# A change to a kernel

A Trainium2 kernel in raw Bass. Each change is traced through the code before it is run; then its result is given, and at the end why.

## The inputs

From the reference program:

~~~python
kernel_name = 'mk_cond_resid_d4_seqx_r2_8cd747'
~~~

The reference program's inputs, by name, type and shape:

~~~text
x: float32 [8, 512, 512]
cond_1024: float32 [8, 512]
mask_Bx1x1xS_ff0: float32 [8, 1, 1, 512]
L0_cond_w_W: float32 [1024, 1024]
L0_cond_w_b: float32 [1024]
L0_cond_wx_W: float32 [512, 512]
L0_cond_wx_b: float32 [512]
L0_cond_wh_W: float32 [512, 512]
L0_cond_wh_b: float32 [512]
L1_cond_Wx: float32 [512, 512]
L1_cond_Wh: float32 [512, 512]
L1_cond_b: float32 [512]
L2_cond_Wx: float32 [512, 512]
L2_cond_Wh: float32 [512, 512]
L2_cond_b: float32 [512]
L3_cond_c_attn_w: float32 [512, 1536]
L3_cond_c_attn_b: float32 [1536]
L3_cond_c_proj_w: float32 [512, 512]
L3_cond_c_proj_b: float32 [512]
L3_cond_uk_w: float32 [512, 512]
L3_cond_uk_b: float32 [512]
L3_cond_uv_w: float32 [512, 512]
L3_cond_uv_b: float32 [512]
~~~

## The kernel

This version passes the check below. Parts that the changes do not touch are left out, as marked.

~~~python
from contextlib import ExitStack
import concourse.bass as bass
from concourse import mybir
F32 = mybir.dt.float32
ALU = mybir.AluOpType
ACT = mybir.ActivationFunctionType
AX = mybir.AxisListType
P = 128
B, T, D = 8, 512, 512
KC = D // P
CH = 16
NCH = T // CH
N = CH * B
G0 = 3 * KC
XW = G0 + KC
SLOTS = 2
LAG12 = [CH + 2, 2 * (CH + 2)]
STEPS = T + LAG12[1]
HR = 2 * CH
XR = 4
# ... lines 21 to 25 left out
BIAS_AT = {}
_at = 0
for _name, _n in BIAS_ROWS:
    BIAS_AT[_name] = _at
    _at += _n
NBIAS = _at
def layers_of(n):
    return [l for l in range(2) if 0 <= n - LAG12[l] < T]
# ... lines 34 to 42 left out
def sum_of(n):
    m, t = divmod(n, CH)
    layer = {0: 0, 2: 1, 4: 2}.get(t)
# ... lines 46 to 51 stand in the diff
        out.append(out[-1] + per_step(n))
    return out
# ... lines 54 to 59 left out
def clear_signals(nc, mem):
    nc.all_engine_barrier(sems_to_clear=mem.sem_range)
def columns_of(rows, j):
    return rows.rearrange("p g (q j r) -> p j g q r", q=KC, j=KC)[:, j]
def scan(nc, mem, sems, a):
    s = sems
    X, h0, h12, xw0, xw12, stage = mem.X, mem.h0, mem.h12, mem.xw0, mem.xw12, mem.stage
    n12 = counts(lambda n: int(bool(layers_of(n))))
    nfill = counts(lambda n: len(fills_of(n)))
    nsum = counts(lambda n: int(sum_of(n) is not None))
    summed = {}
    for n in range(STEPS + 1):
# ... lines 72 to 77 stand in the diff
        return h0[:, n // CH % SLOTS, :, n % CH, :]
    def x_chunk(c):
        return X[:, :, :, c * CH:(c + 1) * CH]
    with nc.Block(no_gpsimd_drain=True) as block:
        @block.sync
        def _(sp):
            def load_tile(i):
                b, tc = tiles[i]
                if i >= XR:
                    sp.wait_ge(s.x_turned, i - XR + 1)
                sp.dma_start(mem.xrows[:, i % XR, :], a["x"][b, tc * P:(tc + 1) * P, :]).then_inc(s.x_in[i % XR], 16)
            def load_layer(l):
                for dst, src in ((mem.wx[l], a[f"L{l}_Wx"]), (mem.wh12[:, l - 1, :, :], a[f"L{l}_Wh"])):
                    sp.dma_start(dst[:, :, :], src.rearrange("(k p) n -> p k n", p=P)).then_inc(s.layer_in[l - 1], 16)
            for i in range(len(tiles)):
                load_tile(i)
                if i == XR - 1:
                    load_layer(1)
                if i == 2 * XR - 1:
# ... lines 97 to 106 stand in the diff
                if n:
                    pe.wait_ge(s.h0_new, n)
                state = h0_at(n - 1) if n else mem.h0_first
                for k in range(KC):
                    for j in range(KC):
                        mm = pe.matmul(mem.ps0[32 * j:32 * j + B, 0:2 * P],
# ... lines 113 to 137 left out
            def fills(n):
                if n >= 2 and nfill[n - 1]:
                    pe.wait_ge(s.fill_kept, nfill[n - 1])
                for f, (layer, c, g) in enumerate(fills_of(n)):
# ... lines 142 to 153 left out
                    mm.then_inc(s.fill_done, 1)
            def turn_tile(i):
                pe.wait_ge(s.x_in[i % XR], 16 * (i // XR + 1))
                if i >= 2:
                    pe.wait_ge(s.x_kept, i - 1)
                for k in range(KC):
# ... lines 160 to 165 stand in the diff
                if layers_of(n):
                    main12(n)
                if fills_of(n):
# ... lines 169 to 174 stand in the diff
                act.wait_ge(s.pre12, n12[n] + 1)
                ls = layers_of(n)
# ... lines 177 to 187 left out
            for n in range(STEPS + 1):
                if n and layers_of(n - 1):
                    tanh12(n - 1)
                if n and tile_of(n - 1) is not None:
# ... lines 192 to 194 left out
                    nc.scalar.copy(X[:, :, b, tc * P:(tc + 1) * P],
                                   mem.xps[i % 2][:, :].rearrange("p (k t) -> p k t", k=KC)).then_inc(s.x_kept, 1)
                if n % CH == 3 and n // CH + 1 < NCH:
                    c = n // CH + 1
                    if c * CH >= P:
                        act.wait_ge(s.x_kept, B * (c * CH // P))
                    act.wait_ge(s.fill_done, nfill[n])
                    nc.scalar.copy(mem.first[:, :, :].rearrange("p k (t b) -> p k t b", b=B),
# ... lines 203 to 208 stand in the diff
                ls = layers_of(n)
# ... lines 210 to 214 left out
                turned = mem.tp12[:, 0:2 * apart].rearrange("p (l x) -> p l x", l=2)[:, :, 0:P].rearrange("p l (q c) -> p l q c", q=KC)
                at = [(n - LAG12[l]) for l in range(2)]
# ... lines 217 to 260 left out
            def step0(n):
# ... lines 262 to 286 left out
                nc.vector.tensor_tensor(mem.held0[:, :, :], mem.gates0[:, KC:2 * KC, :],
                                        state, ALU.mult).then_inc(s.held0, 1)
                dve.wait_ge(s.tanh0, n + 1)
                nc.vector.scalar_tensor_tensor(out=mem.fresh0[:, :, :], in0=mem.gates0[:, KC:2 * KC, :],
                                               scalar=1.0, in1=mem.tanh0[:, :, :],
                                               op0=ALU.subtract, op1=ALU.mult).then_inc(s.fresh0, 1)
                dve.wait_ge(s.fresh0, n + 1)
# ... lines 294 to 299 stand in the diff
                if n and fills_of(n - 1):
# ... lines 301 to 303 left out
                if n and n < T and n % CH == 0:
                    dve.wait_ge(s.fill_kept, nfill[n])
                if n and n % CH == LAG12[0] % CH and n12[n]:
# ... lines 307 to 312 stand in the diff
    loads = []
    for k in range(KC):
        rows = slice(k * P, (k + 1) * P)
# ... lines 316 to 318 left out
    for k in range(KC):
        rows = slice(k * P, (k + 1) * P)
# ... lines 321 to 325 left out
    with nc.Block(no_gpsimd_drain=True) as block:
        @block.sync
        def _(sp):
            for q, (b, tc) in enumerate(tiles):
                if q == XR:
                    sp.dma_start(mem.cond_rows[0:B, :], a["cond"]).then_inc(s.small_in, 16)
                    for name, n in BIAS_ROWS:
                        at = BIAS_AT[name]
                        sp.dma_start(mem.bias_rows[at:at + n, :],
                                     a[names[name]].rearrange("(r c) -> r c", c=P)).then_inc(s.small_in, 16)
                if q >= XR:
                    sp.wait_ge(s.x_turned, q - XR + 1)
                sp.dma_start(mem.xrows[:, q % XR, :],
                             a["x"][b, tc * P:(tc + 1) * P, :]).then_inc(s.x_in[q % XR], 16)
        @block.scalar
        def _(act):
            for i, (dst, src) in enumerate(loads):
                act.dma_start(dst, src).then_inc(s.inputs_in if i < FIRST else s.weights_in, 16)
            for q, (b, tc) in enumerate(tiles):
                if q % 2:
                    act.wait_ge(s.x_turned, q + 1)
                    nc.scalar.copy(mem.X[:, :, b, tc * P:(tc + 1) * P],
                                   mem.xps[q % 2][:, :].rearrange("p (k t) -> p k t", k=KC)).then_inc(s.x_kept1, 1)
            act.wait_ge(s.x_kept, len(tiles) // 2)
            act.wait_ge(s.x_kept1, len(tiles) // 2)
            nc.scalar.copy(mem.first[:, :, :].rearrange("p k (t b) -> p k t b", b=B),
                           mem.X[:, :, :, 0:CH].rearrange("p k b t -> p k t b")).then_inc(s.copied, 1)
            act.wait_ge(s.weights_in, 16 * (len(loads) - FIRST))
        @block.gpsimd
        def _(pool):
            nc.gpsimd.memset(mem.ident[:, :], 0.0).then_inc(s.ident, 1)
            pool.wait_ge(s.ident, 1)
            nc.gpsimd.affine_select(out=mem.ident[:, :], in_=mem.ident[:, :], compare_op=ALU.not_equal,
                                    fill=1.0, base=0, pattern=[[-1, P]],
                                    channel_multiplier=1).then_inc(s.ident, 1)
            nc.gpsimd.memset(mem.xw0[:, :, G0 - KC:G0, :, :], 0.0).then_inc(s.zeroed, 1)
# ... lines 362 to 389 left out
        def _(dve):
# ... lines 391 to 406 left out
            for slot in range(SLOTS):
                for g in range(KC):
                    at = BIAS_AT["wh_b"] + g
                    addend = mem.xw0[:, slot, G0 - KC + g, :, :]
                    nc.vector.tensor_scalar(addend, addend, mem.biasT[:, at:at + 1], None, ALU.add)
            for g in range(G0):
                dve.wait_ge(s.fill_done, g + 1)
                at = g if g < 2 * KC else g + KC
                bias = BIAS_AT["w_b"] + g if g < 2 * KC else BIAS_AT["wx_b"] + g - 2 * KC
# ... lines 416 to 435 stand in the diff
ROWS_OF_LAST = {2: [("rows", 0)], 5: [("rows", 1)], 6: [("rows", 2)], 9: [("rows", 3)]}
OF_NEXT = {11: [("v", 0)], 12: [("k", 0)], 13: [("q", 0)], 14: [("v", 1)], 15: [("v", 2)]}
def jobs_of(i):
    u, l = i // PER, i % PER
    jobs = []
    if u and l in OF_LAST:
        jobs += [(u - 1, *job) for job in OF_LAST[l]]
# ... lines 443 to 548 stand in the diff
    for i in range(UNITS):
# ... lines 550 to 557 left out
        u, hg, qc = unit(i)
# ... lines 559 to 563 left out
    with nc.Block(no_gpsimd_drain=True) as block:
        @block.sync
        def _(sp):
            def load_mask(u):
                if u:
                    sp.wait_ge(s.mask_used, u)
# ... lines 570 to 576 stand in the diff
                    load_mask(u + 2)
                for tc in range(QC):
                    if u + 1 < B:
                        sp.wait_ge(s.product_kept, place[u, "proj", tc] + 1)
                    else:
                        sp.wait_ge(s.out_rows, tc + 1)
                    sp.dma_start(out[u, tc * P:(tc + 1) * P, :].rearrange("t (k c) -> t k c", k=KC),
                                 mem.X[:, :, u, tc * P:(tc + 1) * P]).then_inc(s.out_sent, 16)
            sp.wait_ge(s.out_sent, 16 * QC * B)
        @block.tensor
        def _(pe):
# ... lines 588 to 661 left out
            def weigh(v):
# ... lines 663 to 674 left out
                for kc in range(qc + 1):
                    for g in range(HPG):
                        at = HD * (HPG * hg + g)
                        x = g * (qc + 1) + kc
                        mm = pe.matmul(mem.banks[7][HD * g:HD * (g + 1), cols], mem.v[:, u % 2, kc, at:at + HD],
                                       mem.probsT[v % 2][:, x * P:(x + 1) * P], start=False, stop=(kc == qc),
                                       skip_group_check=True)
                mm.then_inc(s.weighed, 1)
# ... lines 683 to 690 stand in the diff
                    scores(i)
                if 2 <= i < UNITS + 2:
                    turn(i - 2, 0, 2)
                jobs = jobs_of(i) if i < UNITS else []
# ... lines 695 to 769 left out
        def _(dve):
# ... lines 771 to 828 left out
            def sums_of(i):
                u, hg, qc = unit(i)
                slot = i % RING
                dve.wait_ge(s.exps_done, HPG * (i + 1))
                nc.vector.scalar_tensor_tensor(out=mem.sums[:, slot, :], in0=mem.extras[:, slot, 0:EXTRAS * HPG:EXTRAS],
                                               scalar=mem.tail_sum[:, u % 2, qc:qc + 1], in1=mem.sums[:, slot, :],
                                               op0=ALU.mult, op1=ALU.add).then_inc(s.sums_full, 1)
# ... lines 836 to 888 stand in the diff
                    scores_of(i)
                    for job in jobs_of(i):
# ... lines 891 to 893 left out
                if i >= 6 and i % QC == 2:
                    hg = i // QC - 1
                    dve.wait_ge(s.weighed, i - 2)
                    dve.wait_ge(s.turn_kept, ended[i - 2])
                    nc.vector.tensor_tensor(mem.attnT[hg // HG % 2][:, hg % HG, :], mem.banks[7][:, :],
# ... lines 899 to 912 stand in the diff
        @block.gpsimd
        def _(pool):
            def image_in(i):
                u, hg, qc = unit(i)
                pool.wait_ge(s.image_kept, i // QC + 1)
                nc.gpsimd.tensor_copy(mem.probs[qc][:, :, 0], image_scores(i // QC)).then_inc(s.image_in, 1)
            def extras_in(i):
                u, hg, qc = unit(i)
                pool.wait_ge(s.exps_done, HPG * (i + 1))
                nc.gpsimd.tensor_copy(mem.extras[:, i % RING, 1:EXTRAS * HPG:EXTRAS], mem.probs[qc][:, :, 0]).then_inc(s.extras_in, 1)
            for i in range(UNITS + 1):
                if i < UNITS and i % QC == QC - 1:
                    image_in(i)
                if i:
                    extras_in(i - 1)
class Signals:
    def __init__(self, sem):
        self.all = []
        def new(name):
            self.all.append(sem(name))
            return self.all[-1]
        self.small_in = new("small_in")
        self.weights_in = new("weights_in")
# ... lines 936 to 939 left out
        self.zeroed = new("zeroed")
        self.ident = new("ident")
        self.x_turned = new("x_turned")
        self.x_kept = new("x_kept")
        self.x_kept1 = new("x_kept1")
        self.h0_new = new("h0_new")
# ... lines 946 to 962 left out
        self.fill_done = new("fill_done")
# ... lines 964 to 971 stand in the diff
        self.image_zero = new("image_zero")
        self.image_kept = new("image_kept")
# ... lines 974 to 988 stand in the diff
        self.scores_done = new("scores_done")
# ... lines 990 to 996 left out
        self.projected = new("projected")
# ... lines 998 to 1003 stand in the diff
        def sb(stack, name, shape):
            return stack.enter_context(nc.sbuf_tensor(name, shape, F32))
        def bank(name):
            return ctx.enter_context(nc.psum_tensor(name, [P, 512], F32))
# ... lines 1008 to 1014 stand in the diff
        mem.xps = banks[6:8]
        mem.X = sb(ctx, "X", [P, KC, B, T])
        mem.ident = sb(ctx, "ident", [P, P])
        mem.biasT = sb(ctx, "biasT", [P, NBIAS])
        mem.condT = sb(ctx, "condT", [P, KC, B])
        mem.banks = banks
        mem.w_qkv = sb(ctx, "w_qkv", [P, KC, 3 * D])
# ... lines 1022 to 1037 stand in the diff
            mem.gates0 = sb(part, "gates0_sb", [P, 2 * KC, B])
            mem.gated0 = sb(part, "gated0_sb", [P, KC, B])
            mem.mem0 = sb(part, "mem0", [P, KC, B])
            mem.tanh0 = sb(part, "tanh0_sb", [P, KC, B])
# ... lines 1042 to 1049 stand in the diff
                setup(nc, mem, sems, a)
# ... lines 1051 to 1099 stand in the diff
           "wh_W": "L0_cond_wh_W", "wh_b": "L0_cond_wh_b", "L1_Wx": "L1_cond_Wx", "L1_Wh": "L1_cond_Wh",
           "L1_b": "L1_cond_b", "L2_Wx": "L2_cond_Wx", "L2_Wh": "L2_cond_Wh", "L2_b": "L2_cond_b",
# ... lines 1102 to 1120 left out
~~~

## The check

Each version is built for the chip and then run in the instruction-level simulator with its race detector on. The run must end, and the outputs must be finite and agree with the reference within bounds. A version can fail by a data race, a semaphore race, a deadlock, NaN or inf, wrong values, a read of memory that it has not written, or a refusal by the build. The simulator fills memory that was never written with NaN and refuses most reads of bytes that still belong to an earlier tile.

## Change 1, to the kernel above

~~~diff
--- before.py
+++ after.py
@@ -46,6 +46,36 @@
     if layer is not None and 0 <= m - 1 - layer < NCH:
         return layer, m - 1 - layer
     return None
+HG = 4
+HPG = 4
+HD = P // HPG
+QC = T // P
+PER = HG * QC
+UNITS = B * PER
+EXTRAS = 2
+FAR = 32
+MASK_OUT = -10000.0
+FAR_UP = 1.0e30
+HIGHEST = 3.0e38
+TRI = [0, 1 + P, 2 + 3 * P, 3 + 6 * P, 3 + 10 * P]
+RING = 3
+MASK_STEP = T + 20
+EARLY_V = [(0, 0), (0, 1), (0, 2), (1, 1), (1, 2)]
+def tail_plan():
+    v = [("v", u, c, k) for u, c in EARLY_V for k in range(KC)]
+    image = [[("turn", 0, 0), ("turn", 0, 1)], [("turn", 0, 2), ("turn", 0, 3)]]
+    image += [[("k", o)] for o in range(KC)]
+    image += [[("turn", 1, 0), ("turn", 1, 1)], [("turn", 1, 2), ("turn", 1, 3)]]
+    image += [[("image", k)] for k in range(KC)]
+    pieces = [[x] for x in v[:8]] + image + [[x] for x in v[8:]]
+    plan = {}
+    for n in range(T + 1, STEPS):
+        plan[n] = pieces.pop(0) if pieces else []
+        if n >= T + LAG12[0] and len(layers_of(n)) == 1 and pieces and pieces[0][0][0] != "k":
+            plan[n] = plan[n] + (pieces.pop(0) if len(pieces) > STEPS - 1 - n else [])
+    assert not pieces
+    return plan
+TAIL = tail_plan()
 def counts(per_step):
     out = [0]
     for n in range(STEPS + 1):
@@ -72,6 +102,9 @@
         if sum_of(n) is not None:
             summed[sum_of(n)] = nsum[n + 1]
     tiles = TILES[EARLY:]
+    last0, last1 = T - CH, T + 2
+    def tail_of(n, kind):
+        return [x for x in TAIL.get(n, []) if x[0] == kind]
     def tile_of(n):
         return n - TILE_STEP if 0 <= n - TILE_STEP < len(tiles) else None
     def h0_at(n):
@@ -97,10 +130,28 @@
                     load_layer(2)
             sp.wait_ge(s.layer_in[0], 32)
             sp.wait_ge(s.layer_in[1], 32)
+            sp.wait_ge(s.x_turned, len(tiles))
+            for q, src in enumerate((a["qkv_b"][2 * D:3 * D], a["proj_b"])):
+                sp.dma_start(mem.bias_tiles[:, q, :], src.partition_broadcast(P)).then_inc(s.bias_in, 16)
+            def load_weights(dst, src, ready):
+                sp.dma_start(dst[:, :, :], src.rearrange("(k p) n -> p k n", p=P)).then_inc(ready, 16)
+            sp.wait_ge(s.fill_done, nfill[last0])
+            load_weights(mem.w_qkv, a["qkv_w"], s.qkv_in)
             sp.wait_ge(s.update_done, T)
-            for dst, src in ((mem.uk_rows, a["uk_w"]), (mem.uv_rows, a["uv_w"]), (mem.w_proj, a["proj_w"]), (mem.w_qkv, a["qkv_w"])):
-                sp.dma_start(dst[:, :, :], src.rearrange("(k p) n -> p k n", p=P)).then_inc(s.weights_in, 16)
-            sp.wait_ge(s.weights_in, 64)
+            load_weights(mem.image_rows[0], a["uk_w"], s.image_in_rows[0])
+            load_weights(mem.image_rows[1], a["uv_w"], s.image_in_rows[1])
+            sp.wait_ge(s.chunk_sum, summed[0, NCH - 1])
+            sp.dma_start(mem.v_rows[:, :], a["uv_b"].partition_broadcast(B)).then_inc(s.image_bias_in, 16)
+            sp.wait_ge(s.fill_done, nfill[last1])
+            sp.dma_start(mem.mask_all[:, :], a["mask"][0, :].partition_broadcast(P)).then_inc(s.mask_in, 16)
+            sp.dma_start(mem.mask_col[:, :], a["mask"][0, :].rearrange("(k p) -> p k", p=P),
+                         allow_slow_non_contiguous=True).then_inc(s.mask_in, 16)
+            sp.wait_ge(s.image_made, 1)
+            load_weights(mem.w_proj, a["proj_w"], s.proj_in)
+            for ready in (s.qkv_in, *s.image_in_rows, s.image_bias_in, s.proj_in):
+                sp.wait_ge(ready, 16)
+            sp.wait_ge(s.bias_in, 32)
+            sp.wait_ge(s.mask_in, 32)
         @block.tensor
         def _(pe):
             def main0(n):
@@ -160,6 +211,50 @@
                     mm = pe.transpose(mem.xps[i % 2][:, k * P:(k + 1) * P],
                                       mem.xrows[:, i % XR, k * P:(k + 1) * P], mem.ident[:, :])
                 mm.then_inc(s.x_turned, 1)
+            def early_v(u, c, k):
+                q = EARLY_V.index((u, c))
+                if k == 0:
+                    pe.wait_ge(s.qkv_in, 16)
+                    pe.wait_ge(s.h0_new, T)
+                    pe.wait_ge(s.chunk_sum, summed[2, (c + 1) * P // CH - 1])
+                    if q >= 2:
+                        pe.wait_ge(s.v_kept, q - 1)
+                mm = pe.matmul(mem.vps[q % 2][:, :], X[:, k, u, c * P:(c + 1) * P], mem.w_qkv[:, k, 2 * D:3 * D],
+                               start=(k == 0), stop=(k == KC - 1))
+                if k == KC - 1:
+                    mm.then_inc(s.v_made, 1)
+            def turn_image(w, k):
+                q = KC * w + k
+                pe.wait_ge(s.image_in_rows[w], 16)
+                pe.wait_ge(s.x_kept, len(tiles))
+                if q >= 2:
+                    pe.wait_ge(s.turn_kept, q - 1)
+                for o in range(KC):
+                    mm = pe.transpose(mem.xps[q % 2][:, o * P:(o + 1) * P],
+                                      mem.image_rows[w][:, o, k * P:(k + 1) * P], mem.ident[:, :])
+                mm.then_inc(s.turned, 1)
+            def image_k(o):
+                pe.wait_ge(s.turn_kept, KC)
+                for k in range(KC):
+                    mm = pe.matmul(mem.kps[:, B * o:B * (o + 1)], mem.image_T[:, k, o * P:(o + 1) * P],
+                                   mem.condT[:, k, :], start=(k == 0), stop=(k == KC - 1))
+                mm.then_inc(s.image_k_made, 1)
+            def image_v(k):
+                pe.wait_ge(s.turn_kept, 2 * KC)
+                mm = pe.matmul(mem.xps[0][0:B, :], mem.condT[:, k, :], mem.image_T[:, k, :],
+                               start=(k == 0), stop=(k == KC - 1))
+                if k == KC - 1:
+                    mm.then_inc(s.image_made, 1)
+            def tail(n):
+                for kind, *what in TAIL.get(n, []):
+                    if kind == "v":
+                        early_v(*what)
+                    elif kind == "turn":
+                        turn_image(*what)
+                    elif kind == "k":
+                        image_k(*what)
+                    else:
+                        image_v(*what)
             for n in range(STEPS):
                 if n < T:
                     main0(n)
@@ -169,6 +264,7 @@
                     fills(n)
                 if tile_of(n) is not None:
                     turn_tile(tile_of(n))
+                tail(n)
         @block.scalar
         def _(act):
             def tanh12(n):
@@ -203,6 +299,12 @@
                                    x_chunk(c).rearrange("p k b t -> p k t b")).then_inc(s.copied, 1)
                 if n < T:
                     gates(n)
+                for _, w, k in tail_of(n - 1, "turn"):
+                    q = KC * w + k
+                    act.wait_ge(s.turned, q + 1)
+                    if w:
+                        act.wait_ge(s.image_k_made, KC)
+                    nc.scalar.copy(mem.image_T[:, k, :], mem.xps[q % 2][:, :]).then_inc(s.turn_kept, 1)
         @block.vector
         def _(dve):
             def pre12(n):
@@ -294,6 +396,8 @@
                 dve.wait_ge(s.held0, n + 1)
                 nc.vector.tensor_tensor(h0_at(n), mem.held0[:, :, :], mem.fresh0[:, :, :],
                                         ALU.subtract).then_inc(s.h0_new, 1)
+            at = BIAS_AT["qkv_b"]
+            nc.vector.tensor_scalar(mem.q_bias[:, :], mem.biasT[:, at:at + HG], -HD ** -0.5, None, ALU.mult)
             for n in range(STEPS + 1):
                 if n and layers_of(n - 1):
                     pre12(n - 1)
@@ -307,6 +411,78 @@
                     dve.wait_ge(s.fill_kept, nfill[n])
                 if n < T:
                     step0(n)
+                for _, u, c, k in tail_of(n - 1, "v"):
+                    if k == KC - 1:
+                        q = EARLY_V.index((u, c))
+                        dve.wait_ge(s.v_made, q + 1)
+                        dve.wait_ge(s.bias_in, 32)
+                        nc.vector.tensor_tensor(mem.v[:, u, c, :], mem.vps[q % 2][:, :], mem.bias_tiles[:, 0, :],
+                                                ALU.add).then_inc(s.v_kept, 1)
+                for _, o in tail_of(n - 1, "k"):
+                    if o == KC - 1:
+                        dve.wait_ge(s.image_k_made, KC)
+                        col = BIAS_AT["uk_b"]
+                        nc.vector.tensor_tensor(mem.k_column[:, :, :], mem.kps[:, 0:HG * B].rearrange("p (h b) -> p h b", b=B),
+                                                mem.biasT[:, col:col + HG].unsqueeze(2).to_broadcast([P, HG, B]),
+                                                ALU.add).then_inc(s.image_k_kept, 1)
+                for _, k in tail_of(n - 1, "image"):
+                    if k == KC - 1:
+                        dve.wait_ge(s.image_made, 1)
+                        dve.wait_ge(s.image_bias_in, 16)
+                        nc.vector.tensor_tensor(mem.v_rows[0:B, :], mem.xps[0][0:B, :], mem.v_rows[0:B, :], ALU.add)
+                if n == MASK_STEP:
+                    dve.wait_ge(s.fill_done, nfill[last1])
+                    nc.vector.memset(mem.tail_sum[:, :, :], 0.0)
+                    nc.vector.memset(mem.neg_later[:, :, QC - 1:QC], HIGHEST)
+                    for qc in range(QC - 1):
+                        nc.vector.memset(mem.addends[:, TRI[qc]:TRI[qc] + 1], 0.0)
+                    masked(nc, mem, s, dve, 0)
+                    dve.wait_ge(s.drop_made, 1)
+                if MASK_STEP < n <= MASK_STEP + QC:
+                    ins = addends(nc, mem, n - MASK_STEP - 1)
+                    if n == MASK_STEP + QC:
+                        ins.then_inc(s.mask_used, 1)
+                if n == MASK_STEP + QC + 1:
+                    hidden_extreme(nc, mem, s, dve, 0)
+        @block.gpsimd
+        def _(pool):
+            nc.gpsimd.memset(mem.k_image[:, :, :, :], 0.0).then_inc(s.image_zero, 1)
+            nc.gpsimd.memset(mem.drop[:, :], -HIGHEST).then_inc(s.zeroed, 1)
+            pool.wait_ge(s.zeroed, 1)
+            nc.gpsimd.affine_select(out=mem.drop[:, :], in_=mem.drop[:, :], compare_op=ALU.is_ge, fill=FAR_UP, base=0,
+                                    pattern=[[-1, P]], channel_multiplier=1).then_inc(s.drop_made, 1)
+            pool.wait_ge(s.x_turned, len(tiles))
+            nc.gpsimd.memset(mem.pick[:, :, :], 0.0).then_inc(s.zeroed, 1)
+            pool.wait_ge(s.zeroed, 2)
+            for q in range(QC):
+                ins = nc.gpsimd.memset(mem.pick[:, :, FAR * q + 1:FAR * q + EXTRAS * HPG:EXTRAS], 1.0)
+            ins.then_inc(s.picked, 1)
+            pool.wait_ge(s.picked, 1)
+            nc.gpsimd.affine_select(out=mem.pick[:, :, :], in_=mem.pick[:, :, :], compare_op=ALU.is_ge, fill=0.0, base=0,
+                                    pattern=[[-1, B], [0, P]], channel_multiplier=1).then_inc(s.picked, 1)
+            pool.wait_ge(s.picked, 2)
+            nc.gpsimd.affine_select(out=mem.pick[:, :, :], in_=mem.pick[:, :, :], compare_op=ALU.is_ge, fill=0.0, base=0,
+                                    pattern=[[1, B], [0, P]], channel_multiplier=-1).then_inc(s.picked, 1)
+            pool.wait_ge(s.fill_done, nfill[last0])
+            nc.gpsimd.memset(mem.probs_extra[:, :, :], 0.0)
+            pool.wait_ge(s.chunk_sum, summed[0, NCH - 1])
+            nc.gpsimd.memset(mem.hidden_w[:, :, :], 0.0)
+            nc.gpsimd.memset(mem.head_block[:, :], 1.0).then_inc(s.zeroed, 1)
+            pool.wait_ge(s.zeroed, 3)
+            for sign in (1, -1):
+                for q in range(QC):
+                    rows = mem.head_block[FAR * q:FAR * (q + 1), :].rearrange("p (g c) -> p g c", g=HPG)
+                    ins = nc.gpsimd.affine_select(out=rows, in_=rows, compare_op=ALU.is_ge, fill=0.0,
+                                                  base=1 if sign > 0 else 0, pattern=[[2 * sign, HPG], [0, HD]],
+                                                  channel_multiplier=-sign)
+                ins.then_inc(s.head_made, 1)
+                if sign > 0:
+                    pool.wait_ge(s.head_made, 1)
+            pool.wait_ge(s.image_k_kept, 1)
+            pool.wait_ge(s.image_zero, 1)
+            for g in range(HPG):
+                rows = slice(HD * g, HD * (g + 1))
+                nc.gpsimd.tensor_copy(mem.k_image[rows, :, :, g], mem.k_column[rows, :, :].rearrange("p h b -> p b h"))
 def setup(nc, mem, sems, a):
     s = sems
     tiles = TILES[:EARLY]
@@ -416,20 +592,7 @@
                 nc.vector.tensor_scalar(mem.xw0[:, 0, at, :, :],
                                         mem.fillps[g % 2][:, 0:N].rearrange("p (t b) -> p t b", b=B),
                                         mem.biasT[:, bias:bias + 1], None, ALU.add).then_inc(s.fill_kept, 1)
-HG = 4
-HPG = 4
-HD = P // HPG
-QC = T // P
-PER = HG * QC
-UNITS = B * PER
-EXTRAS = 2
-FAR = 32
-MASK_OUT = -10000.0
-FAR_UP = 1.0e30
-HIGHEST = 3.0e38
-TRI = [0, 1 + P, 2 + 3 * P, 3 + 6 * P, 3 + 10 * P]
-RING = 4
-HEAD_START = [("k", 0), ("q", 0), ("v", 0), ("v", 1), ("v", 2)]
+HEAD_START = [("k", 0), ("q", 0)]
 OWN = {0: [("k", 1), ("v", 3)], 1: [("q", 1)], 2: [("hidden", 0)], 4: [("k", 2)], 5: [("q", 2)],
        8: [("k", 3)], 9: [("q", 3)]}
 OF_LAST = {3: [("proj", 0)], 6: [("proj", 1)], 7: [("proj", 2)], 10: [("proj", 3)]}
@@ -443,106 +606,41 @@
     if l in OWN:
         jobs += [(u, *job) for job in OWN[l]]
     if u + 1 < B and l in OF_NEXT:
-        jobs += [(u + 1, *job) for job in OF_NEXT[l]]
+        jobs += [(u + 1, *job) for job in OF_NEXT[l] if job[0] != "v" or (u + 1, job[1]) not in EARLY_V]
     if u and l in ROWS_OF_LAST:
         jobs += [(u - 1, *job) for job in ROWS_OF_LAST[l]]
     return jobs
 def unit(i):
     return i // PER, i % PER // QC, i % QC
-def attention_setup(nc, mem, sems, a):
-    s = sems
-    ukT, uvT = mem.ukT, mem.uvT
-    turns = [(rows, dst, o, k) for rows, dst in ((mem.uk_rows, ukT), (mem.uv_rows, uvT)) for k in range(KC) for o in range(KC)]
-    NTURN = len(turns) // KC
-    with nc.Block(no_gpsimd_drain=True) as block:
-        @block.sync
-        def _(sp):
-            for q, src in enumerate((a["qkv_b"][2 * D:3 * D], a["proj_b"], a["uv_b"])):
-                sp.dma_start(mem.row_biases[0:1, q, :], src.rearrange("(o n) -> o n", o=1)).then_inc(s.small_in, 16)
-        @block.gpsimd
-        def _(pool):
-            nc.gpsimd.memset(mem.ones[0:1, :], 1.0).then_inc(s.ident, 1)
-            nc.gpsimd.memset(mem.drop[:, :], -HIGHEST).then_inc(s.zeroed, 1)
-            nc.gpsimd.memset(mem.pick[:, :, :], 0.0).then_inc(s.zeroed, 1)
-            pool.wait_ge(s.zeroed, 2)
-            nc.gpsimd.affine_select(out=mem.drop[:, :], in_=mem.drop[:, :],
-                                    compare_op=ALU.is_ge, fill=FAR_UP, base=0,
-                                    pattern=[[-1, P]], channel_multiplier=1).then_inc(s.zeroed, 1)
-            for q in range(QC):
-                ins = nc.gpsimd.memset(mem.pick[:, :, FAR * q + 1:FAR * q + EXTRAS * HPG:EXTRAS], 1.0)
-            ins.then_inc(s.picked, 1)
-            pool.wait_ge(s.picked, 1)
-            nc.gpsimd.affine_select(out=mem.pick[:, :, :], in_=mem.pick[:, :, :],
-                                    compare_op=ALU.is_ge, fill=0.0, base=0,
-                                    pattern=[[-1, B], [0, P]], channel_multiplier=1).then_inc(s.picked, 1)
-            pool.wait_ge(s.picked, 2)
-            nc.gpsimd.affine_select(out=mem.pick[:, :, :], in_=mem.pick[:, :, :],
-                                    compare_op=ALU.is_ge, fill=0.0, base=0,
-                                    pattern=[[1, B], [0, P]], channel_multiplier=-1)
-            nc.gpsimd.memset(mem.hidden_w[:, :, :], 0.0)
-            nc.gpsimd.memset(mem.probs_extra[:, :, :], 0.0)
-            nc.gpsimd.memset(mem.head_wide[:, :], 0.0).then_inc(s.head_wide, 1)
-            nc.gpsimd.memset(mem.k_image[:, :, :, :], 0.0).then_inc(s.image_zero, 1)
-        @block.tensor
-        def _(pe):
-            pe.wait_ge(s.ident, 1)
-            pe.wait_ge(s.small_in, 48)
-            for q in range(2):
-                mm = pe.matmul(mem.banks[q][:, :], mem.ones[0:1, :], mem.row_biases[0:1, q, :],
-                               start=True, stop=True)
-            mm.then_inc(s.rows_made, 1)
-            pe.wait_ge(s.head_wide, 2)
-            pe.transpose(mem.banks[6][:, 0:P], mem.head_wide[:, :], mem.ident[:, :]).then_inc(s.head_turned, 1)
-            for q in range(NTURN):
-                if q >= 2:
-                    pe.wait_ge(s.turn_kept, q - 1)
-                for r in range(KC):
-                    rows, dst, o, k = turns[q * KC + r]
-                    mm = pe.transpose(mem.banks[2 + q % 2][:, o * P:(o + 1) * P],
-                                      rows[:, o, k * P:(k + 1) * P], mem.ident[:, :])
-                mm.then_inc(s.turned, 1)
-            pe.wait_ge(s.turn_kept, NTURN)
-            for o in range(KC):
-                for k in range(KC):
-                    pe.matmul(mem.banks[4][:, B * o:B * (o + 1)],
-                              ukT[:, k, o * P:(o + 1) * P], mem.condT[:, k, :],
-                              start=(k == 0), stop=(k == KC - 1))
-            pe.matmul(mem.banks[5][0:B, :], mem.ones[0:1, 0:B], mem.row_biases[0:1, 2, :], start=True, stop=False)
-            for k in range(KC):
-                mm = pe.matmul(mem.banks[5][0:B, :], mem.condT[:, k, :], uvT[:, k, :],
-                               start=False, stop=(k == KC - 1))
-            mm.then_inc(s.image_made, 1)
-        @block.vector
-        def _(dve):
-            dve.wait_ge(s.head_wide, 1)
-            for g in range(HPG):
-                mine = mem.head_wide[HD * g:HD * (g + 1), :].rearrange("p (q c) -> p q c", q=QC)
-                ins = nc.vector.memset(mine[:, :, EXTRAS * g:EXTRAS * (g + 1)], 1.0)
-            ins.then_inc(s.head_wide, 1)
-            nc.vector.memset(mem.tail_sum[:, :, :], 0.0)
-            nc.vector.memset(mem.neg_later[:, :, QC - 1:QC], HIGHEST)
-            dve.wait_ge(s.head_turned, 1)
-            nc.vector.tensor_copy(mem.head_block[:, :], mem.banks[6][:, 0:P])
-            dve.wait_ge(s.rows_made, 1)
-            for q in range(2):
-                nc.vector.tensor_copy(mem.bias_tiles[:, q, :], mem.banks[q][:, :])
-            for q in range(NTURN):
-                dve.wait_ge(s.turned, q + 1)
-                _, dst, _, k = turns[q * KC]
-                nc.vector.tensor_copy(dst[:, k, :], mem.banks[2 + q % 2][:, :]).then_inc(s.turn_kept, 1)
-            dve.wait_ge(s.image_made, 1)
-            dve.wait_ge(s.image_zero, 1)
-            for hg in range(HG):
-                col = BIAS_AT["uk_b"] + hg
-                nc.vector.tensor_scalar(mem.k_column[:, hg, :], mem.banks[4][:, B * hg:B * (hg + 1)],
-                                        mem.biasT[:, col:col + 1], None, ALU.add)
-                for g in range(HPG):
-                    rows = slice(HD * g, HD * (g + 1))
-                    nc.vector.tensor_scalar(mem.k_image[rows, :, hg, g], mem.banks[4][rows, B * hg:B * (hg + 1)],
-                                            mem.biasT[rows, col:col + 1], None, ALU.add)
-            nc.vector.tensor_copy(mem.v_rows[0:B, :], mem.banks[5][0:B, :])
-            at = BIAS_AT["qkv_b"]
-            nc.vector.tensor_scalar(mem.q_bias[:, :], mem.biasT[:, at:at + HG], -HD ** -0.5, None, ALU.mult)
+def masked(nc, mem, s, dve, u):
+    dve.wait_ge(s.mask_in, 32 * (u + 1))
+    if u:
+        dve.wait_ge(s.hidden_exp, u)
+    nc.vector.tensor_scalar(mem.neg_far[:, :], mem.mask_all[:, :], -1.0, -MASK_OUT,
+                            ALU.mult, ALU.add).then_inc(s.mask_made, 1)
+    nc.vector.tensor_scalar(mem.far_col[:, :], mem.mask_col[:, :], -1.0, -MASK_OUT, ALU.mult, ALU.add)
+    dve.wait_ge(s.mask_made, 2 * u + 1)
+    for qc in range(QC - 1):
+        ins = nc.vector.tensor_reduce(mem.neg_later[:, u % 2, qc:qc + 1], mem.neg_far[:, (qc + 1) * P:T], AX.X, ALU.min)
+    ins.then_inc(s.mask_made, 1)
+    dve.wait_ge(s.mask_made, 2 * u + 2)
+    nc.vector.tensor_scalar(mem.later_max[:, u % 2, :], mem.neg_later[:, u % 2, :], -1.0, None,
+                            ALU.mult).then_inc(s.masked_ready, 1)
+def addends(nc, mem, qc):
+    at, n = TRI[qc] + int(qc < QC - 1), P * qc
+    if qc:
+        nc.vector.tensor_scalar(mem.addends[:, at:at + n], mem.mask_all[:, 0:n], -1.0, None, ALU.mult)
+    nc.vector.scalar_tensor_tensor(out=mem.addends[:, at + n:at + n + P], in0=mem.mask_all[:, n:n + P], scalar=-1.0,
+                                   in1=mem.drop[:, :], op0=ALU.mult, op1=ALU.max)
+    return nc.vector.scalar_tensor_tensor(out=mem.replacing[:, qc, :], in0=mem.drop[:, :], scalar=-1.0,
+                                          in1=mem.neg_far[:, n:n + P], op0=ALU.mult, op1=ALU.max)
+def hidden_extreme(nc, mem, s, dve, u):
+    dve.wait_ge(s.mask_used, u + 1)
+    nc.vector.tensor_reduce(mem.neg_inside[:, :], mem.replacing[:, :, :], AX.X, ALU.min).then_inc(s.extreme, 1)
+    dve.wait_ge(s.extreme, 2 * u + 1)
+    nc.vector.tensor_tensor(mem.neg_hidden[:, u % 2, :], mem.neg_inside[:, :], mem.neg_later[:, u % 2, :],
+                            ALU.min).then_inc(s.extreme, 1)
+    dve.wait_ge(s.extreme, 2 * u + 2)
 def attention(nc, mem, sems, a, out):
     s = sems
     order = [(0, *job) for job in HEAD_START]
@@ -570,7 +668,6 @@
                 sp.dma_start(mem.mask_all[:, :], a["mask"][u, :].partition_broadcast(P)).then_inc(s.mask_in, 16)
                 sp.dma_start(mem.mask_col[:, :], a["mask"][u, :].rearrange("(k p) -> p k", p=P),
                              allow_slow_non_contiguous=True).then_inc(s.mask_in, 16)
-            load_mask(0)
             load_mask(1)
             for u in range(B):
                 if u + 2 < B:
@@ -683,8 +780,6 @@
             product(0, "k", 0)
             product(0, "q", 0)
             image_products(mem.banks[4], 0, 0).then_inc(s.image_made, 1)
-            for job in HEAD_START[2:]:
-                product(0, *job)
             pe.wait_ge(s.image_kept, 1)
             for i in range(UNITS + 3):
                 if i < UNITS:
@@ -836,53 +931,15 @@
                 dve.wait_ge(s.sums_full, i + 1)
                 nc.vector.reciprocal(mem.shares[:, slot, :].rearrange("p (g c) -> p g c", g=HPG),
                                      mem.sums[:, slot, :].unsqueeze(2).to_broadcast([P, HPG, HD])).then_inc(s.sums_ready, 1)
-            def masked(u):
-                dve.wait_ge(s.mask_in, 32 * (u + 1))
-                if u:
-                    dve.wait_ge(s.hidden_exp, u)
-                nc.vector.tensor_scalar(mem.neg_far[:, :], mem.mask_all[:, :], -1.0, -MASK_OUT,
-                                        ALU.mult, ALU.add).then_inc(s.mask_made, 1)
-                nc.vector.tensor_scalar(mem.far_col[:, :], mem.mask_col[:, :], -1.0, -MASK_OUT, ALU.mult, ALU.add)
-                dve.wait_ge(s.mask_made, 2 * u + 1)
-                for qc in range(QC - 1):
-                    ins = nc.vector.tensor_reduce(mem.neg_later[:, u % 2, qc:qc + 1], mem.neg_far[:, (qc + 1) * P:T], AX.X, ALU.min)
-                ins.then_inc(s.mask_made, 1)
-                dve.wait_ge(s.mask_made, 2 * u + 2)
-                nc.vector.tensor_scalar(mem.later_max[:, u % 2, :], mem.neg_later[:, u % 2, :], -1.0, None,
-                                        ALU.mult).then_inc(s.masked_ready, 1)
             def hidden_weights(u):
                 dve.wait_ge(s.hidden_exp, u + 1)
                 for qc in range(QC - 1):
                     dst = mem.hidden_w[:, qc:QC - 1, FAR * qc:FAR * qc + EXTRAS * HPG:EXTRAS]
                     ins = nc.vector.tensor_copy(dst, mem.hidden_col[:, qc, qc + 1:QC].unsqueeze(2).to_broadcast([P, QC - 1 - qc, HPG]))
                 ins.then_inc(s.hidden_ready, 1)
-            def hidden_extreme(u):
-                dve.wait_ge(s.mask_used, u + 1)
-                nc.vector.tensor_reduce(mem.neg_inside[:, :], mem.replacing[:, :, :], AX.X, ALU.min).then_inc(s.extreme, 1)
-                dve.wait_ge(s.extreme, 2 * u + 1)
-                nc.vector.tensor_tensor(mem.neg_hidden[:, u % 2, :], mem.neg_inside[:, :], mem.neg_later[:, u % 2, :],
-                                        ALU.min).then_inc(s.extreme, 1)
-                dve.wait_ge(s.extreme, 2 * u + 2)
-            def addends(qc):
-                at, n = TRI[qc] + int(qc < QC - 1), P * qc
-                if qc:
-                    nc.vector.tensor_scalar(mem.addends[:, at:at + n], mem.mask_all[:, 0:n], -1.0, None, ALU.mult)
-                nc.vector.scalar_tensor_tensor(out=mem.addends[:, at + n:at + n + P], in0=mem.mask_all[:, n:n + P], scalar=-1.0,
-                                               in1=mem.drop[:, :], op0=ALU.mult, op1=ALU.max)
-                return nc.vector.scalar_tensor_tensor(out=mem.replacing[:, qc, :], in0=mem.drop[:, :], scalar=-1.0,
-                                                      in1=mem.neg_far[:, n:n + P], op0=ALU.mult, op1=ALU.max)
-            masked(0)
-            for qc in range(QC - 1):
-                nc.vector.memset(mem.addends[:, TRI[qc]:TRI[qc] + 1], 0.0)
-            for qc in range(QC):
-                ins = addends(qc)
-            ins.then_inc(s.mask_used, 1)
             keep(0, "k", 0)
             keep(0, "q", 0)
             hidden_weights(0)
-            for job in HEAD_START[2:]:
-                keep(0, *job)
-            hidden_extreme(0)
             for i in range(UNITS + 3):
                 u, l = i // PER, i % PER
                 if i < UNITS:
@@ -899,14 +956,14 @@
                                             mem.shareT[:, hg % 2, :], ALU.mult).then_inc(s.weighed_kept, 1)
                 if u + 1 < B:
                     if l == 8:
-                        masked(u + 1)
+                        masked(nc, mem, s, dve, u + 1)
                     if l == 10:
                         hidden_weights(u + 1)
                     if l >= 12:
-                        ins = addends(l - 12)
+                        ins = addends(nc, mem, l - 12)
                         if l == 15:
                             ins.then_inc(s.mask_used, 1)
-                            hidden_extreme(u + 1)
+                            hidden_extreme(nc, mem, s, dve, u + 1)
             for tc in range(QC):
                 dve.wait_ge(s.projected, tc + 1)
                 keep_rows(B - 1, tc, mem.banks[tc]).then_inc(s.out_rows, 1)
@@ -964,8 +1021,18 @@
         self.fill_kept = new("fill_kept")
         self.chunk_sum = new("chunk_sum")
         self.copied = new("copied")
+        self.bias_in = new("bias_in")
+        self.qkv_in = new("qkv_in")
+        self.image_in_rows = [new(f"image_rows{w}_in") for w in range(2)]
+        self.image_bias_in = new("image_bias_in")
+        self.proj_in = new("proj_in")
+        self.v_made = new("v_made")
+        self.v_kept = new("v_kept")
+        self.image_k_made = new("image_k_made")
+        self.image_k_kept = new("image_k_kept")
+        self.drop_made = new("drop_made")
+        self.head_made = new("head_made")
         self.layer_in = [new(f"layer{l}_in") for l in (1, 2)]
-        self.rows_made = new("rows_made")
         self.turned = new("turned")
         self.turn_kept = new("turn_kept")
         self.image_made = new("image_made")
@@ -974,15 +1041,6 @@
         self.image_in = new("image_in")
         self.extras_in = new("extras_in")
         self.picked = new("picked")
-        self.head_wide = new("head_wide")
-        self.head_turned = new("head_turned")
-        self.mask_in = new("mask_in")
-        self.mask_made = new("mask_made")
-        self.mask_used = new("mask_used")
-        self.masked_ready = new("masked_ready")
-        self.extreme = new("extreme")
-        self.tail_summed = new("tail_summed")
-        self.hidden_exp = new("hidden_exp")
         self.hidden_ready = new("hidden_ready")
         self.product_done = new("product_done")
         self.product_kept = new("product_kept")
@@ -998,6 +1056,14 @@
         self.out_rows = new("out_rows")
         self.out_sent = new("out_sent")
         self.x_in = [new(f"x_in{q}") for q in range(4)]
+        self.once = len(self.all)
+        self.mask_in = new("mask_in")
+        self.mask_made = new("mask_made")
+        self.mask_used = new("mask_used")
+        self.masked_ready = new("masked_ready")
+        self.extreme = new("extreme")
+        self.tail_summed = new("tail_summed")
+        self.hidden_exp = new("hidden_exp")
 def build(nc, a, out):
     mem = Mem()
     with ExitStack() as ctx:
@@ -1008,7 +1074,7 @@
         sems = Signals(lambda name: ctx.enter_context(nc.semaphore(name)))
         nums = [x.num for x in sems.all]
         assert nums == list(range(nums[0], nums[0] + len(nums)))
-        mem.sem_range = range(nums[0], nums[-1] + 1)
+        mem.sem_range = range(nums[0], nums[sems.once])
         banks = [bank(f"bank{q}") for q in range(8)]
         mem.ps0, mem.ps12, mem.ps0o = banks[0:3]
         mem.fillps = banks[4:6]
@@ -1022,16 +1088,51 @@
         mem.wh0 = sb(ctx, "wh0", [P, KC, G0 // KC, D])
         parts = mem.wh0[:, :, :, :].rearrange("p k g c -> p (k g c)").rearrange("p (s k n) -> p s k n", s=3, k=KC)
         mem.w_proj, *mem.attnT = (parts[:, q, :, :] for q in range(3))
-        mem.uk_rows, mem.uv_rows = mem.attnT
+        mem.image_T, mem.image_rows = mem.w_proj, mem.attnT
+        mem.v = sb(ctx, "v", [P, 2, QC, D])
+        mem.xw0 = mem.v[:, :, :, :].rearrange("p u k d -> p (u k d)").rearrange("p (s g t b) -> p s g t b", s=SLOTS, g=XW, t=CH)
+        rows = sb(ctx, "rows", [P, XR, D])
+        mem.xrows = rows
+        mem.bias_tiles = rows[:, 0:2, :]
+        mem.pick = rows[0:B, 2:4, :].rearrange("p a d -> p (a d)").rearrange("p (b c) -> p b c", b=B)
+        mem.probs_extra = sb(ctx, "probs_extra", [P, QC, P])
+        mem.first = mem.probs_extra
+        states = sb(ctx, "states", [P, SLOTS * KC * CH * B])
+        mem.h0 = states[:, :].rearrange("p (s k t b) -> p s k t b", s=SLOTS, k=KC, t=CH)
+        mem.v_rows = states[0:B, 0:D]
+        mem.hidden_w = states[:, D:D + (QC - 1) * P].rearrange("p (k c) -> p k c", k=QC - 1)
+        mem.head_block = states[:, D + (QC - 1) * P:D + QC * P]
+        sums = sb(ctx, "sums0", [P, 2 * KC * N])
+        stage0 = sums[:, :].rearrange("p (s k n) -> p s k n", s=2, k=KC)
+        mem.neg_far = sums[:, 0:T]
+        mem.replacing = sums[:, T:2 * T].rearrange("p (k c) -> p k c", k=QC)
+        wx1 = sb(ctx, "wx1", [P, KC * D])
+        mem.addends = wx1[:, 0:TRI[-1]]
+        mem.mask_all = wx1[:, TRI[-1]:TRI[-1] + T]
+        at = TRI[-1] + T
+        mem.mask_col, mem.far_col, mem.neg_inside = (wx1[:, at + QC * q:at + QC * (q + 1)] for q in range(3))
+        at += 3 * QC
+        mem.neg_later, mem.later_max, mem.neg_hidden, mem.tail_sum = (
+            wx1[:, at + 2 * QC * q:at + 2 * QC * (q + 1)].rearrange("p (u k) -> p u k", u=2) for q in range(4))
+        at += 8 * QC
+        mem.hidden_col = wx1[:, at:at + (QC - 1) * QC].rearrange("p (q k) -> p q k", q=QC - 1)
+        at += (QC - 1) * QC
+        mem.image_scores = wx1[:, at:at + 2 * HPG].rearrange("p (x g) -> p x g", x=2)
+        at += 2 * HPG
+        mem.sums = wx1[:, at:at + RING * HPG].rearrange("p (x g) -> p x g", x=RING)
+        mem.drop = sb(ctx, "drop", [P, P])
+        mem.k_image = sb(ctx, "k_image", [P, B, HG, HPG])
+        mem.k_column = sb(ctx, "k_column", [P, HG, B])
+        mem.q_bias = sb(ctx, "q_bias", [P, HG])
+        mem.vps = [banks[3], banks[0]]
+        mem.kps = banks[2]
         with ExitStack() as part:
-            mem.h0 = sb(part, "h0", [P, SLOTS, KC, CH, B])
             mem.h0_first = mem.condT[:, :, :]
             mem.h12 = sb(part, "h12", [P, KC, HR, 2, B])
-            mem.wx = [mem.w_qkv, sb(part, "wx1", [P, KC, D]), sb(part, "wx2", [P, KC, D])]
+            mem.wx = [mem.w_qkv, wx1[:, :].rearrange("p (k d) -> p k d", k=KC), sb(part, "wx2", [P, KC, D])]
             mem.wh12 = sb(part, "wh12", [P, 2, KC, D])
-            mem.xw0 = sb(part, "xw0", [P, SLOTS, XW, CH, B])
             mem.xw12 = sb(part, "xw12", [P, 2, 2, KC, CH, B])
-            mem.stage = [sb(part, f"stage{l}", [P, 2, KC, N]) for l in (1, 2)]
+            mem.stage = [stage0, sb(part, "stage2", [P, 2, KC, N])]
             mem.tp0 = sb(part, "tp0", [P, G0 // KC * P])
             mem.tp12 = sb(part, "tp12", [P, 2 * (P + B)])
             mem.pre0 = sb(part, "pre0_sb", [P, G0, B])
@@ -1042,8 +1143,6 @@
             mem.held0 = sb(part, "held0", [P, KC, B])
             mem.fresh0 = sb(part, "fresh0_sb", [P, KC, B])
             mem.sum12 = sb(part, "sum12", [P, 2, KC, B])
-            mem.first = sb(part, "first", [P, KC, N])
-            mem.xrows = sb(part, "xrows", [P, XR, D])
             with ExitStack() as load:
                 mem.bias_rows = sb(load, "bias_rows", [P, P])
                 mem.cond_rows = sb(load, "cond_rows", [P, D])
@@ -1051,49 +1150,16 @@
                 clear_signals(nc, mem)
             scan(nc, mem, sems, a)
             clear_signals(nc, mem)
-        mem.bias_tiles = sb(ctx, "bias_tiles", [P, 2, D])
-        mem.drop = sb(ctx, "drop", [P, P])
-        mem.k_image = sb(ctx, "k_image", [P, B, HG, HPG])
-        mem.k_column = sb(ctx, "k_column", [P, HG, B])
-        mem.v_rows = sb(ctx, "v_rows", [B, D])
-        mem.pick = sb(ctx, "pick", [B, B, P])
-        mem.q_bias = sb(ctx, "q_bias", [P, HG])
-        mem.head_block = sb(ctx, "head_block", [P, P])
-        mem.tail_sum = sb(ctx, "tail_sum", [P, 2, QC])
-        mem.probs_extra = sb(ctx, "probs_extra", [P, QC, P])
-        mem.neg_later = sb(ctx, "neg_later", [P, 2, QC])
-        mem.hidden_w = sb(ctx, "hidden_w", [P, QC - 1, P])
-        with ExitStack() as load:
-            mem.ukT = sb(load, "ukT", [P, KC, D])
-            mem.uvT = sb(load, "uvT", [P, KC, D])
-            mem.row_biases = sb(load, "row_biases", [P, 3, D])
-            mem.head_wide = sb(load, "head_wide", [P, P])
-            mem.ones = sb(load, "ones", [1, P])
-            attention_setup(nc, mem, sems, a)
-            clear_signals(nc, mem)
         mem.qT = sb(ctx, "qT", [P, 2, T])
         mem.kT = sb(ctx, "kT", [P, 2, 1 + T])
-        mem.v = sb(ctx, "v", [P, 2, QC, D])
         mem.probs = [sb(ctx, f"probs{qc}", [P, HPG, 1 + P * (qc + 1)]) for qc in range(QC)]
         mem.probsT = [sb(ctx, f"probsT{q}", [P, HPG * P * (3 + q)]) for q in range(2)]
         mem.extras = sb(ctx, "extras", [P, RING, HPG * EXTRAS])
         mem.shares = sb(ctx, "shares", [P, RING, P])
         mem.shareT = sb(ctx, "shareT", [P, 2, T])
-        mem.mask_all = sb(ctx, "mask_all", [P, T])
-        mem.mask_col = sb(ctx, "mask_col", [P, QC])
-        mem.neg_far = sb(ctx, "neg_far", [P, T])
-        mem.far_col = sb(ctx, "far_col", [P, QC])
-        mem.hidden_col = sb(ctx, "hidden_col", [P, QC - 1, QC])
-        mem.later_max = sb(ctx, "later_max", [P, 2, QC])
-        mem.neg_inside = sb(ctx, "neg_inside", [P, QC])
-        mem.neg_hidden = sb(ctx, "neg_hidden", [P, 2, QC])
-        mem.addends = sb(ctx, "addends", [P, TRI[-1]])
-        mem.replacing = sb(ctx, "replacing", [P, QC, P])
-        mem.image_scores = sb(ctx, "image_scores", [P, 2, HPG])
         mem.v_extra = sb(ctx, "v_extra", [P, 2, D])
         mem.minima = sb(ctx, "minima", [P, RING, HPG])
         mem.neg_max = sb(ctx, "neg_max", [P, RING, HPG])
-        mem.sums = sb(ctx, "sums", [P, RING, HPG])
         attention(nc, mem, sems, a, out)
 _INPUTS = {"x": "x", "cond": "cond_1024", "mask": "mask_Bx1x1xS_ff0",
            "w_W": "L0_cond_w_W", "w_b": "L0_cond_w_b", "wx_W": "L0_cond_wx_W", "wx_b": "L0_cond_wx_b",
~~~

### Trace

1. Hunks in order.
   - Attention constants move up, `RING` 4 to 3, and `tail_plan` and `TAIL` are new.
   - `scan` gets `last0=496`, `last1=514` and `tail_of`.
   - SP in `scan` loads `bias_tiles`, `w_qkv`, `image_rows`, `v_rows`, `mask_all`, `mask_col` and `w_proj`.
   - PE gets early v (banks 3, 0), image turns (banks 6, 7), image k (bank 2) and image v (bank 6).
   - ACT copies turns into `image_T`.
   - DVE makes `q_bias`, v, `k_column`, `v_rows` and the mask of unit 0.
   - A Pool block in `scan` makes `k_image`, `drop`, `pick`, `probs_extra`, `hidden_w` and `head_block`.
   - `attention_setup` and its clear go; three helpers become module functions; `HEAD_START` loses v; `OF_NEXT` is filtered.
   - Signals are added, and seven move behind `once`, outside the clear.
   - Memory is aliased: `v`/`xw0`, `probs_extra`/`first`, `rows`, `states`, `sums0`, `wx1`, `image_T`/`w_proj`.

2. Plan. The pieces are 8 + 2 + 4 + 2 + 4 + 12 = 32; steps 513..547 are 35. One pops per step: v 513–520, turns 521–522, k 523–526, turns 527–528, image 529–532, v 533–544. The doubling condition never holds, `assert not pieces` holds, and the last keep is DVE step 545 of 548.

3. `w_qkv` as `wx[0]`. `fill_done >= nfill[496]` counts all fills of n ≤ 495. Chunk 31 of layer 0 starts at 496, where DVE waits `fill_kept, nfill[n]`, so layer-0 fills are all in that count. The load is ordered after their reads. `probs_extra` over `first` has the same guard; the last ACT write of `first` is at n=483.

4. Does v overwrite live `xw0`? 2·16·16·8 = 4096 equals 2·4·512. PE waits `h0_new, T` before v, and DVE waits `v_made`. Step 511 of layer 0 is finished by then. Input X of (u, c≤2) needs chunk 23 of layer 2, summed at n = 16·26+4 = 420; the `chunk_sum` wait covers it.

5. PSUM. Bank 3 has no other name in the scan. Bank 0 (`ps0`) waits `h0_new, T`. Buffer reuse: q=2 waits `v_kept` 1, q=4 waits 3. Bank 2 is used at 523 after `turn_kept` 4, which stands behind the image load and `update_done, T`. Four groups in bank 2 run one after another, so each start clears bits of finished groups only, which the Trainium skill's PSUM page permits.

6. Turns. q=2 waits `turn_kept` 1, q=4 waits 3, q=7 waits 6. ACT copies pair (n-1) at its step n, after `tanh12(n-1)`, whose `main12` PE issued before the tail. For w=1 ACT waits `image_k_made` 4, met at 526, before the turns of 527. `image_v` waits `turn_kept` 8, then writes bank 6. `w_proj` loads after `image_made` 1. No cycle appears and no live `image_T` is overwritten.

7. `states`. Size 1024: slot 0 holds `v_rows` on 8 partitions, slot 1 holds `hidden_w` (384) and `head_block` (128). Chunk 31 sits in slot 1. Pool and SP wait `summed[0, 31]`, the sum at n=512, after every h0 step. SP also waited `update_done, T`. Closed by those waits, with the sum body left out.

8. `sums0` and `wx1`. Layer 1 chunk 31 starts at 496+18 = 514, the sum of layer 0 chunk 31 that its fills wait for is at 512, so its fills are n ≤ 513 and inside `nfill[514]`. `mask_all` DMA waits that count; DVE waits it at 532 before writing `neg_far`. Offsets in `wx1`: 1283, 1795, 1807, 1839, 1851, 1859, 1871, below 2048.

9. `rows`. `bias_tiles` takes tiles 0–1, `pick` takes 2–3 (8·128 = 1024). Both wait `x_turned, len(tiles)`, the last PE read of `xrows`.

10. Mask helpers. `masked(0)` needs `mask_in` 32, then `mask_made` 1 and 2. `addends` run at n=533..536, `mask_used` becomes 1, `hidden_extreme` at 537 takes `extreme` to 2. In attention `load_mask(1)` waits `mask_used` 1 and `masked(1)` waits `mask_in` 64. Would a clear break this? The range ends at `nums[sems.once]`, exclusive, so these seven persist; `image_made`, `turned` and `zeroed` restart at 0.

11. `head_block`. Pass one keeps 1+2g−p ≥ 0, pass two p−2g ≥ 0, so p is 2g or 2g+1. The old transpose set exactly rows 32q+2g, 32q+2g+1 on columns of g. This rests on the channel index counting from the operand's start; the Trainium skill does not say. `head_made` 1 separates the passes.

12. Pool's last instructions, the four `k_image` copies, carry no increment. Attention's PE reads `k_image` behind `clear_signals`, an all-engine barrier. Whether that barrier drains Pool under `no_gpsimd_drain=True` is not printed. This remains a small risk. Operands are legal: Pool touches SBUF only, and DVE takes one PSUM input each time.

13. Space in bytes, attention. X 65536, ident 512, biasT about 150, condT 128, w_qkv and wh0 49152, v 16384, rows 8192, probs_extra 2048, states 4096, sums0 4096, wx1 8192, small four 1168: about 159650. Then qT 4096, kT 4104, probs 20544, probsT 14336, extras 96, shares 1536, shareT 4096, v_extra 4096, minima and neg_max 96: 53000. Total about 212650 against about 212,800 (about 208 KiB). It fits narrowly; a fourth `RING` slot would add 576, which explains 3.

14. Space, setup. 159650 + h12 8192 + wx2 8192 + wh12 16384 + xw12 8192 + stage2 4096 + tp 2624 + small tiles 1536 + load 2560 = about 211430. It fits.

15. `RING` 3. Unit i and i−3 share a slot. Pool writes `extras` after exps of i, hence after `scores(i)` on PE. `turn(i-3)` has its first part at PE step i−1, before `scores(i)`; the Trainium skill's TensorE page says matmuls complete in program order. `sums` is read by DVE before the scores of i are kept. The PE read of `shares` is in left-out lines and cannot be placed.

16. Removed v jobs. `place` no longer has the five early keys. The lines of `weigh` that wait for v are left out; nothing printed looks those keys up.

17. Weighing. Every printed alias has a wait covering its last reader. The riskiest new access is mask data over `wx1`, closed by `fill_done, nfill[last1]`. Remaining doubts are the `shares` ring, the `weigh` lookup, Pool's unsignalled tail and the narrow space. The forecast is a pass.

Verdict before the run: it passes the check (chance of passing: 71 in 100).

### Result

The version passed the check. It also gave the right result on a Trainium2 chip.

## Why change 1 passed

A near version failed with a data race:

~~~text
PsumBankConflict: PSUM bank conflict (core 0): PE WRITE(bank2) and the earlier DVE READ(bank2) both use PSUM bank 2, partitions 0-31, and nothing orders them: the earlier instruction is DVE instruction #6892 and engine PE is only synchronized with DVE instructions through #6890.
Prior Instruction I-55988 : DVE TensorScalarPtr out=[dt.float32@k_image_set:[[128, 32], [16, 8]]] in=[dt.float32@bank2_set:[[512, 32], [1, 8]], dt.float32@biasT_set+40:[[48, 32], [1, 1]]] op0=AluOpType.add reverse0=False op1=AluOpType.bypass reverse1=False apply_transpose=False is_tensor_scalar_addr=False is_scalar_tensor_tensor=False is_tensor_tensor_scan=False negate_second_output=False 
[cut]
~~~

From that version to this one (the hunks that bear on the fault; one other is left out):

~~~diff
--- before.py
+++ after.py
@@ -397,12 +397,4 @@
                 nc.vector.tensor_tensor(h0_at(n), mem.held0[:, :, :], mem.fresh0[:, :, :],
                                         ALU.subtract).then_inc(s.h0_new, 1)
-            def keep_image_k(o):
-                col = BIAS_AT["uk_b"] + o
-                nc.vector.tensor_scalar(mem.k_column[:, o, :], mem.kps[:, B * o:B * (o + 1)],
-                                        mem.biasT[:, col:col + 1], None, ALU.add)
-                for g in range(HPG):
-                    rows = slice(HD * g, HD * (g + 1))
-                    nc.vector.tensor_scalar(mem.k_image[rows, :, o, g], mem.kps[rows, B * o:B * (o + 1)],
-                                            mem.biasT[rows, col:col + 1], None, ALU.add)
             at = BIAS_AT["qkv_b"]
             nc.vector.tensor_scalar(mem.q_bias[:, :], mem.biasT[:, at:at + HG], -HD ** -0.5, None, ALU.mult)
@@ -428,7 +420,10 @@
                                                 ALU.add).then_inc(s.v_kept, 1)
                 for _, o in tail_of(n - 1, "k"):
-                    dve.wait_ge(s.image_k_made, o + 1)
-                    dve.wait_ge(s.image_zero, 1)
-                    keep_image_k(o)
+                    if o == KC - 1:
+                        dve.wait_ge(s.image_k_made, KC)
+                        col = BIAS_AT["uk_b"]
+                        nc.vector.tensor_tensor(mem.k_column[:, :, :], mem.kps[:, 0:HG * B].rearrange("p (h b) -> p h b", b=B),
+                                                mem.biasT[:, col:col + HG].unsqueeze(2).to_broadcast([P, HG, B]),
+                                                ALU.add).then_inc(s.image_k_kept, 1)
                 for _, k in tail_of(n - 1, "image"):
                     if k == KC - 1:
@@ -484,4 +479,9 @@
                 if sign > 0:
                     pool.wait_ge(s.head_made, 1)
+            pool.wait_ge(s.image_k_kept, 1)
+            pool.wait_ge(s.image_zero, 1)
+            for g in range(HPG):
+                rows = slice(HD * g, HD * (g + 1))
+                nc.gpsimd.tensor_copy(mem.k_image[rows, :, :, g], mem.k_column[rows, :, :].rearrange("p h b -> p b h"))
 def setup(nc, mem, sems, a):
     s = sems
~~~

The place that could most easily have broken is PSUM bank 2, `mem.kps = banks[2]`. PE fills it in four groups, one per `image_k(o)`, at steps 523 to 526, and DVE reads it. `image_k(1)` itself waits only for `turn_kept, KC`, which is already met, and no printed wait holds it until DVE has read group 0; `main12`, whose body is left out, runs between the groups, but the message below shows that its waits did not cover such a read.

What keeps it right is the read side: `if o == KC - 1:` followed by `dve.wait_ge(s.image_k_made, KC)`. All four groups have completed before DVE's single `tensor_tensor` reads the bank.

The near version read after every group, with `dve.wait_ge(s.image_k_made, o + 1)` and then `keep_image_k(o)`. The message names DVE #6892, a `k_image` write reading `bank2_set` from column 0, so group 0, against a later PE write to the same bank on partitions 0-31. That write is likely `image_k(1)`. PE was synchronized only through #6890. The columns differ, but the rule goes by bank and 32-partition quadrant: the Trainium skill's PSUM page says so, and the message agrees.

The `k_image` writes, four per group in the near version, became four copies on Pool, which reads `k_column` in SBUF after `image_k_kept`, so they no longer touch the bank. The skill's page gives a collision as a hardware error. The near version on the chip is not run; this version gave the right result there.

The trace in hindsight. Step 5 came closest: it took bank 2 and found that PE's groups run one after another. It tested PE against PE only. The DVE read of the bank and its wait `image_k_made, KC` appear in no step, so the riskiest place was not closed. Step 17 chose "mask data over `wx1`" instead.

Step 13 is false in "biasT about 150": the message gives `biasT_set` a row of 48 elements, 192 bytes. The total becomes 212696, leaving little of about 212,800.

Steps 3 and 7 leaned on left-out bodies; steps 15 and 16 named the left-out `shares` read and `weigh` lookup; step 11 guessed the channel index. The pass settles, for the simulator, those doubts, the build's space and Pool's unsignalled copies; the chip result was right too.

To carry over. When a PSUM bank is filled by several matmul groups and another engine reads the results, check every read against the next group's write by bank and quadrant, not by column, and find the wait that puts the read after the last group or holds the next group back.
